# A change to a kernel

A Trainium2 kernel in raw Bass. Each change is traced through the code before it is run; then its result is given, and at the end why.

## The inputs

The reference program's inputs, by name, type and shape:

~~~text
L0_attn_x: float32 [8, 512, 128]
L0_attn_Wq: float32 [128, 128]
L0_attn_bq: float32 [128]
L0_attn_Wk: float32 [128, 128]
L0_attn_bk: float32 [128]
L0_attn_Wv: float32 [128, 128]
L0_attn_bv: float32 [128]
L0_attn_Wo: float32 [128, 128]
L0_attn_bo: float32 [128]
L0_ffn_Wqkv: float32 [6, 128, 3072]
L0_ffn_q_scale: float32 [6, 64]
L0_ffn_k_scale: float32 [6, 64]
L0_ffn_Wo: float32 [6, 1024, 128]
L0_ffn_ln_g: float32 [6, 128]
L0_ffn_ln_b: float32 [6, 128]
L0_ffn_W1: float32 [6, 128, 682]
L0_ffn_b1: float32 [6, 682]
L0_ffn_W2: float32 [6, 341, 128]
L0_ffn_b2: float32 [6, 128]
L1_attn_Wq: float32 [128, 128]
L1_attn_bq: float32 [128]
L1_attn_Wk: float32 [128, 128]
L1_attn_bk: float32 [128]
L1_attn_Wv: float32 [128, 128]
L1_attn_bv: float32 [128]
L1_attn_Wp: float32 [128, 128]
L1_attn_bp: float32 [128]
L1_ffn_W_r: float32 [128, 128]
L1_ffn_W_k: float32 [128, 128]
L1_ffn_W_v: float32 [128, 128]
L1_ffn_mu_r: float32 [128]
L1_ffn_mu_k: float32 [128]
~~~

## The kernel

This version passes the check below. Parts that the changes do not touch are left out, as marked.

~~~python
import math
from contextlib import ExitStack, contextmanager
import numpy as np
import concourse.bass as bass
from concourse import mybir
F32 = mybir.dt.float32
BF16 = mybir.dt.bfloat16
I32 = mybir.dt.int32
ALU = mybir.AluOpType
ACT = mybir.ActivationFunctionType
AX = mybir.AxisListType
D = 128
NB = 8
T = 512
NT = T // 128
LN_EPS = 1e-5
H = 16
HD = D // H
# ... lines 19 to 23 left out
DH = 64
# ... lines 25 to 27 left out
NC = 4
CH = H // NC
# ... lines 30 to 32 left out
MASKED = -1e37
# ... lines 34 to 42 left out
    def next(self, sem, n=1):
        count = self.used.get(sem.name, (sem, 0))[1] + n
        self.used[sem.name] = (sem, count)
        return count
# ... lines 47 to 74 left out
        last = nc.vector.scalar_tensor_tensor(out=y, in0=t, scalar=1.5, in1=y, op0=ALU.add, op1=ALU.mult)
# ... lines 76 to 78 left out
def layernorm_pass(nc, name, C, sem, src, xc, sq, dst_parts, arrived=None, added=None, loads=None, fills=None):
    with ExitStack() as ctx:
        def sb(n, shape, dt=F32):
            return ctx.enter_context(nc.sbuf_tensor(f"{name}_{n}", shape, dt))
# ... lines 83 to 109 left out
                nc.tensor.matmul(mean_ps[b % 2][:], C["inv"][:], src[:, b, :], start=True, stop=True).then_inc(mean_ready, 1)
# ... lines 111 to 135 left out
        def _(v):
            tally = Tally()
            def add(b):
# ... lines 139 to 149 left out
            nc.vector.tensor_scalar(var[:], var_ps[:], LN_EPS, None, ALU.add).then_inc(step, 1)
# ... lines 151 to 157 left out
def attention_pass(nc, name, C, x, w, rope, x_in=None, added=None):
    wq_d, bqkv_d, wk_d, wv_d, bv_d, wo_d, bo_d = w
    with ExitStack() as ctx:
        def sb(n, shape, dt=F32):
            return ctx.enter_context(nc.sbuf_tensor(f"{name}_{n}", shape, dt))
        sem = ctx.enter_context(semaphore_set(nc, name))
# ... lines 164 to 173 stand in the diff
        parts = sb("parts", [D, SPLIT, 2, T], BF16)
        left = sb("left", [D, 2, T])
        qs = [sb(f"qs{i}", [ROWS, H, T], BF16) for i in range(2)]
        ks = [sb(f"ks{i}", [ROWS, H, T], BF16) for i in range(2)]
        vt = [sb(f"vt{i}", [D, NT, H, VW]) for i in range(2)]
# ... lines 179 to 189 left out
        loaded_pe, loaded_act, loaded_dve = sem("wpe"), sem("wact"), sem("wdve")
        loaded_pool = sem("wpool")
        filled = sem("filled")
        arrived = None if x_in is None else [sem(f"x{i}") for i in range(4)]
        def loads(sp):
            if x_in is not None:
                for i in range(4):
                    sp.dma_start(x[:, 2 * i:2 * i + 2, :], x_in[:, 2 * i:2 * i + 2, :]).then_inc(arrived[i], 16)
            for dst, src in ((wq, wq_d), (wk, wk_d), (wv, wv_d), (wo, wo_d)):
# ... lines 199 to 205 stand in the diff
            sp.dma_start(bv[:], bv_d.partition_broadcast(D)).then_inc(loaded_dve, 16)
        def fills(pool):
            done = Tally()
            for i in range(2):
                nc.gpsimd.memset(ks[i][64:ROWS], 1.0).then_inc(filled, 1)
                pool.wait_ge(filled, done.next(filled))
                nc.gpsimd.memset(vt[i][:], 0.0).then_inc(filled, 1)
                pool.wait_ge(filled, done.next(filled))
                nc.gpsimd.memset(vt[i][:, :, :, HD:HD + 1], 1.0).then_inc(filled, 1)
                pool.wait_ge(filled, done.next(filled))
        layernorm_pass(nc, f"{name}_ln", C, sem, x, lambda b: xn[:, b, :], qk, lambda b: [(slice(0, D), xn[:, b, :])],
                       arrived=None if x_in is None else [arrived[b // 2] for b in range(NB)], added=added, loads=loads, fills=fills)
        pair = [ctx.enter_context(nc.psum_tensor(f"{name}_pair{i}", [D, 2, T], F32)) for i in range(2)]
        st = [ctx.enter_context(nc.psum_tensor(f"{name}_st{i}", [D, T], F32)) for i in range(3)]
        op = ctx.enter_context(nc.psum_tensor(f"{name}_o", [D, T], F32))
        xs_ready = sem("xs")
# ... lines 222 to 226 left out
        turned = sem("turned")
# ... lines 228 to 235 left out
        s_ready = sem("sready")
# ... lines 237 to 248 left out
        wo_ready = sem("wor")
        rows_used = sem("rowsused")
# ... lines 251 to 257 stand in the diff
            unit(1, 2, 1, 0, None)
            with eng.Fori(0, NB // 2 - 2) as i:
# ... lines 260 to 266 left out
        def _(sp):
            def unit(par, s, m, e, f):
                seen = Tally()
                def load_heads(half, p):
                    h = slice(8 * half, 8 * half + 8)
                    for i in range(SPLIT):
                        r = i * SPLIT * HD
                        sp.dma_start(ks[p][r:r + SPLIT * HD, h, :],
                                     scratch[p][1].rearrange("j (e h) t -> (j e) h t", e=HD)[:, h, :]).then_inc(qs_full[half], 16)
                        for j in range(SPLIT):
                            r = (i * SPLIT + j) * HD
                            sp.dma_start(qs[p][r:r + HD, h, :],
                                         scratch[p][0, i].rearrange("(e h) t -> e h t", e=HD)[:, h, :]).then_inc(qs_full[half], 16)
# ... lines 280 to 341 left out
        def _(act):
            act.wait_ge(loaded_act, 16)
            def unit(par, s, m, e, f):
# ... lines 345 to 360 left out
                for n in range(H):
# ... lines 362 to 368 left out
                    if n == (2 if rope is None else 1) and m is not None:
                        nc.scalar.activation(xs[:], xn[:, m, :], ACT.Copy).then_inc(xs_ready, 1)
                    if n == 3 and f is not None:
                        act.wait_ge(of_ps, seen.next(of_ps))
                        nc.scalar.activation(of[:], pair[0][:, 0, :], ACT.Copy).then_inc(of_ready, 1)
                    if n == QK_STEP and s is not None:
                        act.wait_ge(proj_ready, seen.next(proj_ready))
                        nc.scalar.activation(qk[:, 0, :], pair[0][:, 0, :], ACT.Identity, bias=bqk[:, 0:1])
                        nc.scalar.activation(qk[:, 1, :], pair[0][:, 1, :], ACT.Identity, bias=bqk[:, 1:2]).then_inc(qk_ready, 1)
# ... lines 378 to 386 left out
                seen.next(pv_done, before + (H - 2 if e is not None else 0))
                seen.settle(act)
# ... lines 389 to 395 stand in the diff
                    v.wait_ge(otr_ready, seen.next(otr_ready))
                    o = pair[1][:, 0, :].rearrange("p (t r c) -> p t r c", t=NT, r=4)
                    nc.vector.reciprocal(rsum[:], o[:, :, :, HD]).then_inc(dve_step, 1)
                    v.wait_ge(dve_step, seen.next(dve_step))
                    nc.vector.tensor_tensor(ot[:, :, 4 * HD * g:4 * HD * (g + 1)].rearrange("p t (r e) -> p t r e", r=4),
                                            o[:, :, :, 0:HD], rsum[:].unsqueeze(3).to_broadcast([D, NT, 4, HD]),
                                            ALU.mult).then_inc(pair_dve[1], 1)
# ... lines 403 to 412 left out
                def maxima(n, i):
# ... lines 414 to 420 stand in the diff
                    if m is not None:
# ... lines 422 to 424 left out
                    if m is not None and n == 3:
                        v.wait_ge(v_ready, seen.next(v_ready))
                        nc.vector.tensor_tensor(vt[par][:, :, :, 0:HD], pair[1][:, 0, :].rearrange("p (k h e) -> p k h e", k=NT, e=HD),
                                                bv[:].rearrange("p (h e) -> p h e", e=HD).unsqueeze(1).to_broadcast([D, NT, H, HD]),
                                                ALU.add).then_inc(pair_dve[1], 1)
                    if f is not None and n == 4:
                        v.wait_ge(wo_ready, seen.next(wo_ready))
                        nc.vector.scalar_tensor_tensor(out=x[:, f, :], in0=pair[1][:, 0, :], scalar=bo[:, 0:1], in1=x[:, f, :],
# ... lines 433 to 442 stand in the diff
                        maxima(n, 1)
                    if s is not None and n == split_slots[0]:
                        ready = qk_ready if rope is None else rotated
                        v.wait_ge(ready, seen.next(ready))
                    if s is not None:
                        for k, slot in enumerate(split_slots):
                            if slot == n:
                                split(k)
                seen.settle(v)
# ... lines 452 to 458 stand in the diff
                before = 0 if f is None else 4
                def read(i):
                    if due[i] is not None:
                        pe.wait_ge(due[i], seen.next(due[i]))
                    due[i] = None
                def claim(i, released_by):
                    read(i)
                    due[i] = released_by
# ... lines 467 to 480 left out
                def maxima(n, i):
# ... lines 482 to 486 left out
                    last.then_inc(s_ready, 1)
# ... lines 488 to 491 left out
                        last = nc.tensor.transpose(pair[1][:, 0, 128 * t:128 * t + 128], oe[:, 128 * t:128 * t + 128], C["ident"][:])
# ... lines 493 to 501 left out
                for n in range(H):
# ... lines 503 to 529 left out
                    if n == 4 and f is not None:
                        if m is None:
                            read(0)
                        claim(1, pair_dve[1])
# ... lines 534 to 546 stand in the diff
                        pv(n - 1, 1 - par, before + 4 * n)
                    if n == 1 and e is not None:
# ... lines 549 to 554 left out
                            last = nc.tensor.transpose(pair[0][:, 0, 128 * t:128 * t + 128], ot[:, t, :], C["ident"][:])
                        last.then_inc(of_ps, 1)
                    if n == QK_STEP and s is not None:
                        claim(0, pair_act)
                        nc.tensor.matmul(pair[0][:, 0, :], wq[:], xn[:, s, :], start=True, stop=True)
                        nc.tensor.matmul(pair[0][:, 1, :], wk[:], xn[:, s, :], start=True, stop=True).then_inc(proj_ready, 1)
# ... lines 561 to 574 left out
def local_stack(nc, C, xs, x, x_kept, A):
    with ExitStack() as ctx:
        def sb(n, shape, dt=F32):
            return ctx.enter_context(nc.sbuf_tensor(f"l_{n}", shape, dt))
# ... lines 579 to 581 left out
        wo, w1, w2 = sb("wo", [D, INNER // D, D]), sb("w1", [D, 2 * DI]), sb("w2", [D, 3, D])
        vec = sb("vec", [D, NVEC])
# ... lines 584 to 591 stand in the diff
        sq = [sb(f"sq{a}", [D, 2, T]) for a in range(2)]
        sqs = [sb(f"sqs{a}", [D, T]) for a in range(2)]
        qn, kn = sb("qn", [D, 2, T]), sb("kn", [D, 2, T])
        kbd = [sb(f"kbd{i}", [D, 2, KC]) for i in range(2)]
        norm = sb("norm", [D, NT * 2 * CH + NT])
# ... lines 597 to 600 left out
        NSS = NT * 2 * CH
# ... lines 602 to 608 left out
        va_all = sb("va", [D, NC, NT, CH * DH])
        va = [va_all[:, c] for c in range(NC)]
        ot = sb("ot", [D, INNER // D, T])
        xcn, fsq = sb("xcn", [D, T]), sb("fsq", [D, T])
        xng, xnf = fsq, xc
# ... lines 614 to 620 stand in the diff
        wqkv_full, qkvec_full, pbd_full = ([sem(f"{n}{i}") for i in range(2)] for n in ("wqkv_full", "qkvec_full", "pbd_full"))
        def load_early(sp, p, l):
            sp.dma_start(wqkv[p][:], A["wqkv"][l]).then_inc(wqkv_full[p], 16)
            sp.dma_start(qkvec[p][:], A["vec"][l][:, 0:4]).then_inc(qkvec_full[p], 16)
        def load_late(sp, l):
            sp.dma_start(wo[:], A["wo"][l]).then_inc(S["late_pe"], 16)
            sp.dma_start(w1[:], A["w1"][l]).then_inc(S["late_pe"], 16)
            sp.dma_start(w2[:], A["w2"][l]).then_inc(S["late_pe"], 16)
            sp.dma_start(vec[:], A["vec"][l]).then_inc(S["late_dve"], 16)
            sp.dma_start(vec_act[:], A["vec"][l]).then_inc(S["late_act"], 16)
        def loads(sp):
            sp.dma_start(x_kept, x[:]).then_inc(S["kept"], 16)
            sp.dma_start(p[:].rearrange("p a b -> p (a b)"), A["mask"]).then_inc(S["mask_full"], 16)
            sp.dma_start(block4[:], A["block4"]).then_inc(S["consts_pe"], 16)
            sp.dma_start(tab[:], A["tab"]).then_inc(S["consts_dve"], 16)
# ... lines 636 to 638 left out
        def fills(pool):
            done = Tally()
            nc.gpsimd.memset(xs[64:128, :, 0:1], 0.0).then_inc(S["filled"], 1)
# ... lines 642 to 648 stand in the diff
                pool.wait_ge(S["filled"], done.next(S["filled"]))
            for i in range(2):
                nc.gpsimd.memset(pbd[i][:], 0.0).then_inc(S["filled"], 1)
                pool.wait_ge(S["filled"], done.next(S["filled"]))
            pool.wait_ge(S["mask_full"], 16)
            nc.gpsimd.tensor_copy(mask[:], p[:].rearrange("p a b -> p (a b)").rearrange("p (a b) -> p a b", a=2)).then_inc(S["filled"], 1)
            pool.wait_ge(S["filled"], done.next(S["filled"]))
# ... lines 656 to 658 left out
        layernorm_pass(nc, "b_ln", C, sem, x, lambda b: centred_tokens[:, T * b:T * b + T], sq[0], skewed, loads=loads, fills=fills)
        R = [ctx.enter_context(nc.psum_tensor(f"l_r{i}", [D, 2, T], F32)) for i in range(4)]
# ... lines 661 to 676 left out
        def live(c, lag, b, prev):
            return b is not None if c >= lag else prev is not None
        @block.sync
        def _(sp):
            def body(par, l, start, b, prev):
# ... lines 682 to 687 left out
                for c in range(NC):
                    if live(c, 3, b, prev):
                        sp.wait_ge(S["pbd_free"], seen.next(S["pbd_free"]))
                        sp.wait_ge(S["pt_ready"], seen.next(S["pt_ready"]))
                        band, turned = pbd[c % 2], pt[c % 2]
# ... lines 693 to 713 left out
        def _(pool):
            def body(par, l, start, b, prev):
# ... lines 716 to 730 left out
                for c in range(NC):
# ... lines 732 to 738 left out
                    if b is not None:
                        pool.wait_ge(S["sq_ready"], seen.next(S["sq_ready"]))
                        nc.gpsimd.tensor_tensor(sqs[0][:], sq[0][:, 0, :], sq[0][:, 1, :], ALU.add)
                        nc.gpsimd.tensor_tensor(sqs[1][:], sq[1][:, 0, :], sq[1][:, 1, :], ALU.add).then_inc(S["sq_sum"], 1)
                        nc.gpsimd.engine_nop().then_inc(S["sq_free"], 1)
                        for a in range(2):
                            pool.wait_ge(S["rq_ready"], seen.next(S["rq_ready"]))
                            nc.gpsimd.tensor_tensor(u[buf][:, 2 * a, :], t[a][:, 0, :], t[a][:, 3, :], ALU.subtract)
                            nc.gpsimd.tensor_tensor(u[buf][:, 2 * a + 1, :], t[a][:, 2, :], t[a][:, 1, :], ALU.add).then_inc(S["ra_ready"], 1)
                    if c == NC - 1:
                        seen.settle(pool)
                    if live(c, 2, b, prev):
                        pool.wait_ge(S["rec_ready"], seen.next(S["rec_ready"]))
                        nc.gpsimd.tensor_tensor(p[:], p[:], srec[:].unsqueeze(2).to_broadcast([D, NT * CH, 2 * WIN]),
                                                ALU.mult).then_inc(S["pn_ready"], 1)
                seen.settle(pool)
            layers(pool, body)
# ... lines 756 to 761 stand in the diff
                if start and prev is not None:
                    act.sem_inc(S["late_act"], -16)
                if b is not None:
                    nc.scalar.activation(xc[:], xs[:, b, 0:T], ACT.Copy).then_inc(S["xc_ready"], 1)
                def seeds(lo, hi, wanted, ready):
# ... lines 767 to 781 stand in the diff
                        act.drain().then_inc(S["sq_ready"], 1)
                    if has_var:
                        act.wait_ge(S["centred"], seen.next(S["centred"]))
                        nc.scalar.activation(fsq[:], xcn[:], ACT.Square).then_inc(S["fsq_ready"], 1)
                    if has_ss and c == 3:
# ... lines 787 to 792 stand in the diff
                        act.drain().then_inc(S["r2_act"], 1)
                    def expand():
                        act.wait_ge(S["rn_ready"], seen.next(S["rn_ready"]))
                        nc.scalar.activation(rnx[:], rn[:, 0:NSS].unsqueeze(2).to_broadcast([D, NSS, HALF]), ACT.Copy)\
                            .then_inc(S["rnx_ready"], 1)
                    def place_upper_band():
                        act.wait_ge(S["pt_ready_act"], seen.next(S["pt_ready_act"]))
# ... lines 800 to 815 left out
                    if has_var:
                        act.wait_ge(S["xng_ready"], seen.next(S["xng_ready"]))
# ... lines 818 to 823 stand in the diff
                        cc = (c - 3) % NC
                        nc.scalar.activation(ot[:, 2 * cc:2 * cc + 2, :], R[1][:], ACT.Copy).then_inc(S["ot_ready"], 1)
                    if c == 3 and prev is not None:
# ... lines 827 to 833 stand in the diff
            layers(act, body)
        @block.vector
        def _(v):
            v.wait_ge(S["consts_dve"], 16)
            unread = {"ra": 0}
            def body(par, l, start, b, prev):
                seen = Tally()
# ... lines 841 to 849 left out
                def rotate(a):
# ... lines 851 to 860 left out
                    nc.vector.engine_nop().then_inc(S["r0_dve"] if a == 0 else S["r1_dve"], 1)
                def transpose_p(c):
                    if live(c, 3, b, prev):
                        v.wait_ge(S["pt_free"], seen.next(S["pt_free"]))
                        v.wait_ge(S["pn_ready"], seen.next(S["pn_ready"]))
                        nc.vector.transpose(pt[c % 2][:].rearrange("p a u i -> p u a i"),
                                            p[:].rearrange("p u (a j) -> p u a j", a=2)).then_inc(S["pt_ready"], 1)
                        nc.vector.engine_nop().then_inc(S["pt_ready_act"], 1)
                for c in range(NC):
# ... lines 870 to 873 left out
                    def read_norm():
                        v.wait_ge(S["ss_ready"], seen.next(S["ss_ready"]))
                        nc.vector.tensor_scalar(norm[:, 0:NSS], R[3][:, 0, 0:NSS], 1e-24, None, ALU.max).then_inc(S["norm_ready"], 1)
                        nc.vector.engine_nop().then_inc(S["norm_read"], 1)
# ... lines 878 to 880 left out
                    if c == 3 and prev is not None:
                        v.wait_ge(S["wo_ready"], seen.next(S["wo_ready"]))
                        nc.vector.tensor_tensor(xs[0:64, prev, 0:T], xs[0:64, prev, 0:T], R[2][0:64, 0, :], ALU.add).then_inc(S["step"], 1)
                        nc.vector.tensor_tensor(xs[64:128, prev, 1:T + 1], xs[64:128, prev, 1:T + 1], R[2][64:128, 0, :],
                                                ALU.add).then_inc(S["x_ready"], 1)
                        v.wait_ge(S["step"], seen.next(S["step"]))
                        v.wait_ge(S["mean_ready"], seen.next(S["mean_ready"]))
                        nc.vector.tensor_tensor(xcn[:], xs[:, prev, 0:T], R[2][:, 1, :], ALU.subtract).then_inc(S["centred"], 1)
                    if c == 3 and has_ss:
                        read_norm()
                    if has_var:
                        v.wait_ge(S["var_ready"], seen.next(S["var_ready"]))
                        nc.vector.tensor_scalar(norm[:, NSS:], R[3][:, 1, 0:NT], LN_EPS, None, ALU.add).then_inc(S["normv_ready"], 1)
                        nc.vector.engine_nop().then_inc(S["normv_read"], 1)
# ... lines 895 to 897 left out
                    if has_var:
                        v.wait_ge(S["bc_ready"], seen.next(S["bc_ready"]))
                        nc.vector.scalar_tensor_tensor(out=xng[:], in0=xcn[:], scalar=vec[:, 4:5], in1=R[2][:, 0, :],
                                                       op0=ALU.mult, op1=ALU.mult).then_inc(S["xng_ready"], 1)
                    if live(c, 2, b, prev):
                        v.wait_ge(S["s_ready"], seen.next(S["s_ready"]))
                        sc = R[3][:].rearrange("p a b -> p (a b)").rearrange("p (u k) -> p u k", k=2 * WIN)
                        nc.vector.tensor_reduce(out=smax[:], in_=sc, op=ALU.max, axis=AX.X).then_inc(S["step"], 1)
# ... lines 906 to 912 stand in the diff
                                                R[0][:, 1 - a, :].unsqueeze(1).to_broadcast([D, 2, T]), ALU.mult).then_inc(S[ready], 1)
                        nc.vector.engine_nop().then_inc(S["r0_dve_b"], 1)
# ... lines 915 to 920 left out
                    if live(c, 2, b, prev):
                        v.wait_ge(S["p_ready"], seen.next(S["p_ready"]))
                        nc.vector.tensor_reduce(out=ssum[:], in_=p[:], op=ALU.add, axis=AX.X).then_inc(S["step"], 1)
                        v.wait_ge(S["step"], seen.next(S["step"]))
                        nc.vector.reciprocal(srec[:], ssum[:]).then_inc(S["rec_ready"], 1)
                    if has_ss and c < 3:
                        scale_by_norm(0)
                    if c == 3:
                        if prev is not None:
# ... lines 930 to 936 stand in the diff
                            v.wait_ge(S["f_ready"], seen.next(S["f_ready"]))
                            nc.vector.scalar_tensor_tensor(out=xs[0:64, prev, 0:T], in0=R[2][0:64, 0, :], scalar=vec[0:64, 8:9],
                                                           in1=xs[0:64, prev, 0:T], op0=ALU.add, op1=ALU.add)
                            nc.vector.scalar_tensor_tensor(out=xs[64:128, prev, 1:T + 1], in0=R[2][64:128, 0, :], scalar=vec[64:128, 8:9],
                                                           in1=xs[64:128, prev, 1:T + 1], op0=ALU.add, op1=ALU.add).then_inc(S["ffn_done"], 1)
# ... lines 942 to 948 left out
        def _(pe):
# ... lines 950 to 956 stand in the diff
                    if prev is not None:
# ... lines 958 to 960 left out
                def read(i):
                    for n in due[i]:
                        pe.wait_ge(S[n], seen.next(S[n]))
                    due[i] = []
                def claim(i, *released_by):
                    read(i)
                    due[i] = list(released_by)
                def output_products(first, last):
                    for j in range(first, last):
                        product = nc.tensor.matmul(R[2][:, 0, :], wo[:, j, :], ot[:, j, :], start=(j == 0), stop=(j == INNER // D - 1),
                                                   skip_group_check=True)
                    return product
                for c in range(NC):
                    pv_before = live(c - 1, 3, b, prev) if c else prev is not None
                    has_ss, has_var = live(c, 1, b, prev), c == 3 and prev is not None
                    def sums_of_squares():
                        claim(3)
                        pe.wait_ge(S["sq_sum"], seen.next(S["sq_sum"]))
                        for k in range(NT):
# ... lines 980 to 988 stand in the diff
                        for half in range(2):
                            o = 2 * D * c + D * half
                            for n in due[0][:1]:
                                pe.wait_ge(S[n], seen.next(S[n]))
                            due[0] = due[0][1:]
# ... lines 994 to 996 left out
                    elif pv_before:
                        pe.drain().then_inc(S["pbd_free"], 1)
                        pe.drain().then_inc(S["pt_free"], 1)
# ... lines 1000 to 1008 left out
                    if c == 3 and prev is not None:
                        pe.wait_ge(S["x_ready"], seen.next(S["x_ready"]))
                        nc.tensor.matmul(R[2][:, 1, :], C["inv"][:], xs[:, prev, 0:T], start=True, stop=True).then_inc(S["mean_ready"], 1)
                    if c == 3 and has_ss:
                        sums_of_squares()
                    if has_var:
                        if not has_ss:
                            claim(3)
# ... lines 1017 to 1023 stand in the diff
                        if c == 0:
                            pe.wait_ge(S["xc_ready"], seen.next(S["xc_ready"]))
                        claim(2, "r2_act")
                        for k in range(NT):
                            o = 2 * INNER + CH * DH * c
                            last = nc.tensor.matmul(R[2][:, k // 2, 256 * (k % 2):256 * (k % 2) + 256], xc[:, 128 * k:128 * k + 128],
                                                    wqkv[par][:, o:o + CH * DH], start=True, stop=True)
                            if k < 2 and pv_before:
# ... lines 1032 to 1042 stand in the diff
                                    for pair in range(2):
                                        W, heads = 4 * g + w, slice(64 * pair, 64 * pair + 64)
                                        last = nc.tensor.matmul(R[3][32 * w:32 * w + 32, pair, 128 * g:128 * g + 128],
# ... lines 1046 to 1048 left out
                        last.then_inc(S["s_ready"], 1)
# ... lines 1050 to 1072 left out
                    if live(c, 3, b, prev):
# ... lines 1074 to 1077 left out
                        for bank in range(CH // 2):
                            for g in range(NT):
                                span = NT + 1 if g < NT - 1 else NT
                                for side in range(2):
                                    h, q = 2 * bank + side, 64 * side
                                    o = ((bank * NT + g) * 2 + side) * WIN
                                    last = nc.tensor.matmul(R[1][q:q + 64, bank, 128 * g:128 * g + WIN * span], va[cc][:, g, DH * h:DH * h + DH],
                                                            pbd[c % 2][:, 0:span, o:o + WIN], start=(g == 0), stop=(g == NT - 1),
                                                            skip_group_check=True)
                        last.then_inc(S["pv_ready"], 1)
                    if c == 3 and prev is not None:
# ... lines 1089 to 1096 stand in the diff
                                                 stop=True).then_inc(S["a_ready" if half else "g_ready"], 1)
                            o += n
                        seen.settle(pe)
                        for i, n in enumerate(FCH):
                            pe.wait_ge(S["h_ready"], seen.next(S["h_ready"]))
                            last = nc.tensor.matmul(R[2][:, 0, :], w2[0:n, i, :], hid[i][0:n, :], start=(i == 0), stop=(i == 2))
# ... lines 1103 to 1109 stand in the diff
                    for i in range(4):
                        read(i)
                seen.settle(pe)
            layers(pe, body, hinted=True)
def gated_mix_pass(nc, C, x, wr_d, wk_d, wv_d, mu_d, out):
    with ExitStack() as ctx:
        def sb(n, shape, dt=F32):
            return ctx.enter_context(nc.sbuf_tensor(f"d_{n}", shape, dt))
        sem = ctx.enter_context(semaphore_set(nc, "d"))
        xn = sb("xn", [D, NB, T + 1])
# ... lines 1120 to 1122 left out
        prev = [[sb(f"prev{p}{a}", [D, T]) for a in range(2)] for p in range(2)]
# ... lines 1124 to 1127 left out
        w_pe, w_pool, filled = sem("wpe"), sem("wpool"), sem("filled")
        prev_ready, mix_ready, r_ready, k_ready = sem("prev"), sem("mix"), sem("r"), sem("k")
# ... lines 1130 to 1135 left out
        def fills(pool):
            done = Tally()
            nc.gpsimd.memset(xn[:, :, 0:1], 0.0).then_inc(filled, 1)
# ... lines 1139 to 1213 left out
def make_constants(nc, C):
    with ExitStack() as ctx:
# ... lines 1216 to 1218 left out
        def _(pool):
            nc.gpsimd.memset(C["ident"][:], 0.0).then_inc(step, 1)
# ... lines 1221 to 1224 left out
def model(nc, A, out):
    with ExitStack() as ctx:
        C = {"ident": ctx.enter_context(nc.sbuf_tensor("ident", [D, D], F32)),
             "inv": ctx.enter_context(nc.sbuf_tensor("inv", [D, D], F32))}
# ... lines 1229 to 1232 left out
        xs = ctx.enter_context(nc.sbuf_tensor("xs", [D, NB, T + 1], F32))
        x = ctx.enter_context(nc.sbuf_tensor("x", [D, NB, T], F32))
        def stack_result(b):
            return [(slice(0, 64), xs[0:64, b, 0:T]), (slice(64, 128), xs[64:128, b, 1:T + 1])]
# ... lines 1237 to 1243 stand in the diff
    freqs = np.arange(n, dtype=np.float32)[:, None] * inv[None, :].astype(np.float32)
    return np.cos(freqs).astype(np.float32), np.sin(freqs).astype(np.float32)
def layouts(inputs):
    g = {k: np.asarray(v) for k, v in inputs.items()}
    col = lambda *v: np.ascontiguousarray(np.stack(v, axis=-1))
    a = {"x": np.ascontiguousarray(g["L0_attn_x"].reshape(NB * T, D).T)}
    by_place = np.arange(D).reshape(H, HD).T.reshape(-1)
    for n, p in ((0, "L0_attn_"), (1, "L1_attn_")):
        a[f"L{n}_wq"], a[f"L{n}_wk"], a[f"L{n}_wv"] = g[p + "Wq"][:, by_place], g[p + "Wk"][:, by_place], g[p + "Wv"]
        a[f"L{n}_bqk"] = col(g[p + "bq"], g[p + "bk"])[by_place]
        a[f"L{n}_bv"] = g[p + "bv"]
        a[f"L{n}_wo"] = g[p + ("Wo" if n == 0 else "Wp")]
# ... lines 1256 to 1266 stand in the diff
    a["wo"] = g["L0_ffn_Wo"].reshape(DEPTH, INNER // D, D, D).transpose(0, 2, 1, 3)
    a["w1"] = g["L0_ffn_W1"]
    w2 = np.zeros((DEPTH, 3 * D, D), np.float32)
    w2[:, :DI] = g["L0_ffn_W2"]
    a["w2"] = w2.reshape(DEPTH, 3, D, D).transpose(0, 2, 1, 3)
# ... lines 1272 to 1282 left out
    cos, sin = rope_tables(T, DH)
# ... lines 1284 to 1287 left out
    inv = (np.float32(1.0) / scale).astype(np.float32)
# ... lines 1289 to 1293 left out
    a["mask"] = np.concatenate([np.tile(m, (1, 2)) for m in tiles], axis=1).astype(np.float32) * np.float32(MASKED)
# ... lines 1295 to 1309 left out
~~~

## The check

Each version is built for the chip and then run in the instruction-level simulator with its race detector on. The run must end, and the outputs must be finite and agree with the reference within bounds. A version can fail by a data race, a semaphore race, a deadlock, NaN or inf, wrong values, a read of memory that it has not written, or a refusal by the build. The simulator fills memory that was never written with NaN and refuses most reads of bytes that still belong to an earlier tile.

## Change 1, to the kernel above

~~~diff
--- before.py
+++ after.py
@@ -164,10 +164,12 @@
         xn = sb("xn", [D, NB, T])
         wq, wk, wv, wo = sb("wq", [D, D]), sb("wk", [D, D]), sb("wv", [D, D]), sb("wo", [D, D])
         bqk = sb("bqk", [D, 2])
+        if rope is not None:
+            wq_pair, wk_pair, bqk_pair = sb("wqp", [D, D]), sb("wkp", [D, D]), sb("bqkp", [D, 2])
         bo = sb("bo", [D, 1])
         bv = sb("bv", [D, D])
         if rope is not None:
-            cos, sin, turn = sb("cos", [D, T]), sb("sin", [D, T]), sb("turn", [D, D])
+            cos, sin = sb("cos", [D, T]), sb("sin", [D, T])
             rs = sb("rs", [D, 2, T])
         xs = sb("xs", [D, T])
         qk = sb("qk", [D, 2, T])
@@ -199,7 +201,9 @@
                 sp.dma_start(dst[:], src).then_inc(loaded_pe, 16)
             sp.dma_start(bqk[:], bqkv_d).then_inc(loaded_act, 16)
             if rope is not None:
-                sp.dma_start(turn[:], rope[2]).then_inc(loaded_pe, 16)
+                sp.dma_start(wq_pair[:], rope[2]).then_inc(loaded_pe, 16)
+                sp.dma_start(wk_pair[:], rope[3]).then_inc(loaded_pe, 16)
+                sp.dma_start(bqk_pair[:], rope[4]).then_inc(loaded_dve, 16)
                 sp.dma_start(sin[:], rope[1]).then_inc(loaded_dve, 16)
                 sp.dma_start(cos[:], rope[0]).then_inc(loaded_pool, 16)
             sp.dma_start(bo[:], bo_d).then_inc(loaded_dve, 16)
@@ -251,7 +255,8 @@
         rparts_free = sem("rpfree")
         block = ctx.enter_context(nc.Block())
         SC = HD ** -0.5
-        QK_STEP, ROWS_STEP = (4, 9) if rope is None else (5, 8)
+        QK_STEP, ROWS_STEP = (4, 9) if rope is None else (4, 8)
+        PAIR_STEP = 2
         def program(eng, unit):
             unit(1, 0, None, None, None)
             unit(0, 1, 0, None, None)
@@ -389,7 +394,7 @@
             program(act, unit)
         @block.vector
         def _(v):
-            v.wait_ge(loaded_dve, 32 if rope is None else 48)
+            v.wait_ge(loaded_dve, 32 if rope is None else 64)
             def unit(par, s, m, e, f):
                 seen = Tally()
                 def normalise(g):
@@ -414,7 +419,7 @@
                     v.wait_ge(s_ready, seen.next(s_ready))
                     nc.vector.tensor_reduce(out=nmax[:, n, 2 * i:2 * i + 2], in_=pair[i][:], op=ALU.max,
                                             axis=AX.X, negate=True).then_inc(pair_dve[i], 1)
-                split_slots = (4, 5, 6, 7, 8) if rope is None else (8, 8, 9, 9, 9)
+                split_slots = (4, 5, 6, 7, 8) if rope is None else (6, 7, 7, 8, 9)
                 for n in range(H):
                     if n == H - 2:
                         seen.settle(v)
@@ -433,10 +438,11 @@
                                                        op0=ALU.add, op1=ALU.add).then_inc(pair_dve[1], 1)
                     if e is not None and n in (5, 9, 13):
                         normalise(n // 4 - 1)
-                    if s is not None and rope is not None and n == 6:
+                    if s is not None and rope is not None and n == PAIR_STEP:
                         v.wait_ge(turned, seen.next(turned))
                         for a in range(2):
-                            last = nc.vector.tensor_tensor(rs[:, a, :], pair[1][:, a, :], sin[:], ALU.mult)
+                            last = nc.vector.scalar_tensor_tensor(out=rs[:, a, :], in0=pair[1][:, a, :], scalar=bqk_pair[:, a:a + 1],
+                                                                  in1=sin[:], op0=ALU.add, op1=ALU.mult)
                         last.then_inc(sin_ready, 1)
                         v.drain().then_inc(pair_dve[1], 1)
                     if m is not None:
@@ -452,7 +458,7 @@
             program(v, unit)
         @block.tensor
         def _(pe):
-            pe.wait_ge(loaded_pe, 64 if rope is None else 80)
+            pe.wait_ge(loaded_pe, 64 if rope is None else 96)
             due = {0: None, 1: None}
             def unit(par, s, m, e, f):
                 seen = Tally()
@@ -534,13 +540,10 @@
                         nc.tensor.matmul(pair[1][:, 0, :], wo[:], of[:], start=True, stop=True).then_inc(wo_ready, 1)
                     if n in (5, 9, 13) and e is not None:
                         transposed_output()
-                    if n == 6 and rope is not None and s is not None:
-                        if m is None:
-                            read(0)
+                    if n == PAIR_STEP and rope is not None and s is not None:
                         claim(1, pair_dve[1])
-                        for a in range(2):
-                            last = nc.tensor.matmul(pair[1][:, a, :], turn[:], qk[:, a, :], start=True, stop=True)
-                        last.then_inc(turned, 1)
+                        nc.tensor.matmul(pair[1][:, 0, :], wq_pair[:], xn[:, s, :], start=True, stop=True)
+                        nc.tensor.matmul(pair[1][:, 1, :], wk_pair[:], xn[:, s, :], start=True, stop=True).then_inc(turned, 1)
                     if n == 0 and f is not None:
                         pv(H - 1, par, 4)
                     if n > 0 and e is not None:
@@ -584,8 +587,8 @@
         vec_act = sb("vec_act", [D, NVEC])
         tab = sb("tab", [D, 4, T])
         mask = sb("mask", [D, 2, T], BF16)
-        ident16 = sb("ident16", [D, D], BF16)
         block4 = sb("block4", [D, CH])
+        zeros = sb("zeros", [D, 2, NT * 2 * CH])
         xc = sb("xc", [D, T])
         t = [x[:, 4 * a:4 * a + 4, :] for a in range(2)]
         u = [sb(f"u{i}", [D, 4, T]) for i in range(2)]
@@ -614,7 +617,7 @@
         hid = [fsq, xcn, sb("hid2", [D, T])]
         names = ("late_pe late_act late_dve late_free wqkv_free qkvec_free consts_pe consts_dve xc_ready q_dve q_act k_dve k_act v_act sq_free "
                  "r2_act r0_dve r1_dve r3_dve rq_ready ra_ready sq_sum sq_ready ss_ready norm_read norm_ready seed_ready rn_ready var_ready normv_read normv_ready seedv_ready rnv_ready rnx_ready b_ready r0_dve_b "
-                 "qn_ready kn_ready kbd_full s_ready t_ready p_ready rec_ready pn_ready pt_ready pt_ready_act pt_free pbd_free "
+                 "mask_placed r3_touched r3_cleared qn_ready kn_ready kbd_full s_ready t_ready p_ready rec_ready pn_ready pt_ready pt_ready_act pt_free pbd_free "
                  "va_ready pv_ready ot_ready wo_ready x_ready mean_ready centred fsq_ready bc_ready xng_ready "
                  "xnf_ready g_ready a_ready gelu_ready h_ready f_ready ffn_done step pstep kept fetched mask_full filled").split()
         S = {n: sem(n) for n in names}
@@ -642,7 +645,7 @@
             pool.wait_ge(S["filled"], done.next(S["filled"]))
             nc.gpsimd.memset(seed_bias[:], BITS_BIAS).then_inc(S["filled"], 1)
             pool.wait_ge(S["filled"], done.next(S["filled"]))
-            nc.gpsimd.tensor_copy(ident16[:], C["ident"][:]).then_inc(S["filled"], 1)
+            nc.gpsimd.memset(zeros[:], 0.0).then_inc(S["filled"], 1)
             pool.wait_ge(S["filled"], done.next(S["filled"]))
             for i in range(2):
                 nc.gpsimd.memset(kbd[i][:], 0.0).then_inc(S["filled"], 1)
@@ -756,6 +759,8 @@
         @block.scalar
         def _(act):
             act.sem_inc(S["sq_free"], 1)
+            act.wait_ge(S["r3_touched"], 2)
+            nc.scalar.activation(R[3][:, :, 0:NSS], zeros[:], ACT.Copy).then_inc(S["r3_cleared"], 1)
             nc.scalar.preload_act_table_set("exp_and_others")
             def body(par, l, start, b, prev):
                 seen = Tally()
@@ -767,15 +772,22 @@
                     act.wait_ge(wanted, seen.next(wanted))
                     nc.scalar.activation(seed[:, lo:hi], norm[:, lo:hi].bitcast(I32), ACT.Exp, bias=seed_bias[:],
                                          scale=BITS_TO_LOG).then_inc(ready, 1)
+                def place_mask():
+                    nc.scalar.activation(R[3][:], mask[:], ACT.Copy).then_inc(S["mask_placed"], 1)
                 for c in range(NC):
                     has_ss, has_var = live(c, 1, b, prev), c == 3 and prev is not None
                     if has_ss and c < 3:
                         seeds(0, NSS, S["norm_ready"], S["seed_ready"])
+                        if not live(c, 2, b, prev):
+                            nc.scalar.activation(R[3][:, :, 0:NSS], zeros[:], ACT.Copy).then_inc(S["r3_cleared"], 1)
                     if b is not None:
                         act.wait_ge(S["sq_free"], seen.next(S["sq_free"]))
                         for half in range(2):
                             act.wait_ge(S["q_act"], seen.next(S["q_act"]))
                             nc.scalar.activation(sq[0][:, half, :], R[0][:, half, :], ACT.Square).then_inc(S["q_dve"], 1)
+                    if c < 3 and live(c, 2, b, prev):
+                        place_mask()
+                    if b is not None:
                         for half in range(2):
                             act.wait_ge(S["k_act"], seen.next(S["k_act"]))
                             nc.scalar.activation(sq[1][:, half, :], R[1][:, half, :], ACT.Square).then_inc(S["k_dve"], 1)
@@ -787,6 +799,8 @@
                         seeds(0, NSS, S["norm_ready"], S["seed_ready"])
                     if has_var:
                         seeds(NSS, NSS + NT, S["normv_ready"], S["seedv_ready"])
+                    if c == 3 and live(c, 2, b, prev):
+                        place_mask()
                     def copy_v():
                         act.wait_ge(S["v_act"], seen.next(S["v_act"]))
                         nc.scalar.activation(va[c], R[2][:].rearrange("p a (k f) -> p (a k) f", k=2), ACT.Copy).then_inc(S["va_ready"], 1)
@@ -818,6 +832,8 @@
                         nc.scalar.activation(xnf[:], xng[:], ACT.Identity, bias=vec_act[:, 9:10]).then_inc(S["xnf_ready"], 1)
                     if live(c, 2, b, prev):
                         act.wait_ge(S["t_ready"], seen.next(S["t_ready"]))
+                        if b is not None:
+                            nc.scalar.activation(R[3][:, :, 0:NSS], zeros[:], ACT.Copy).then_inc(S["r3_cleared"], 1)
                         nc.scalar.activation(p[:], p[:], ACT.Exp, scale=QK_SCALE).then_inc(S["p_ready"], 1)
                     if live(c, 3, b, prev):
                         act.wait_ge(S["pv_ready"], seen.next(S["pv_ready"]))
@@ -827,7 +843,7 @@
                         seen.settle(act)
                         for i, n in enumerate(FCH):
                             act.wait_ge(S["g_ready"], seen.next(S["g_ready"]))
-                            nc.scalar.activation(hid[i][0:n, :], R[(2, 3, 0)[i]][0:n, 0, :], ACT.Gelu,
+                            nc.scalar.activation(hid[i][0:n, :], R[(2, 1, 0)[i]][0:n, 0, :], ACT.Gelu,
                                                  bias=vec_act[0:n, 10 + i:11 + i]).then_inc(S["gelu_ready"], 1)
                         nc.scalar.preload_act_table_set("exp_and_others")
                 seen.settle(act)
@@ -906,7 +922,8 @@
                         v.wait_ge(S["step"], seen.next(S["step"]))
                         nc.vector.tensor_tensor(p[:], sc, smax[:].unsqueeze(2).to_broadcast([D, NT * CH, 2 * WIN]),
                                                 ALU.subtract).then_inc(S["t_ready"], 1)
-                        nc.vector.engine_nop().then_inc(S["r3_dve"], 1)
+                        if b is None:
+                            nc.vector.engine_nop().then_inc(S["r3_dve"], 1)
                     def scale_by_norm(a):
                         dst, ready = ((qn, "qn_ready"), (kn, "kn_ready"))[a]
                         nc.vector.tensor_tensor(dst[:], u[par1][:, 2 * a:2 * a + 2, :],
@@ -930,7 +947,7 @@
                             for i, n in enumerate(FCH):
                                 v.wait_ge(S["a_ready"], seen.next(S["a_ready"]))
                                 v.wait_ge(S["gelu_ready"], seen.next(S["gelu_ready"]))
-                                nc.vector.scalar_tensor_tensor(out=hid[i][0:n, :], in0=R[(2, 3, 0)[i]][0:n, 1, :],
+                                nc.vector.scalar_tensor_tensor(out=hid[i][0:n, :], in0=R[(2, 1, 0)[i]][0:n, 1, :],
                                                                scalar=vec[0:n, 5 + i:6 + i], in1=hid[i][0:n, :],
                                                                op0=ALU.add, op1=ALU.mult).then_inc(S["h_ready"], 1)
                             seen.settle(v)
@@ -950,7 +967,9 @@
             pe.sem_inc(S["pbd_free"], 2)
             pe.sem_inc(S["pt_free"], 2)
             pe.wait_ge(S["consts_pe"], 16)
-            due = {0: [], 1: [], 2: [], 3: []}
+            for bank in range(2):
+                nc.tensor.matmul(R[3][:, bank, :], C["inv"][:], xs[:, bank, 0:T], start=True, stop=True).then_inc(S["r3_touched"], 1)
+            due = {0: [], 1: [], 2: [], 3: ["r3_cleared"]}
             def body(par, l, start, b, prev):
                 seen = Tally()
                 if start:
@@ -980,9 +999,9 @@
                             for a in range(2):
                                 o = (k * 2 + a) * CH
                                 last = nc.tensor.matmul(R[3][:, 0, o:o + CH], sqs[a][:, 128 * k:128 * k + 128], block4[:],
-                                                        start=True, stop=True)
+                                                        start=False, stop=True, skip_group_check=True)
                         last.then_inc(S["ss_ready"], 1)
-                        due[3] = ["norm_read"]
+                        due[3] = ["norm_read"] if live(c, 2, b, prev) else ["norm_read", "r3_cleared"]
                     if has_ss and c < 3:
                         sums_of_squares()
                     if b is not None:
@@ -1017,7 +1036,7 @@
                         pe.wait_ge(S["fsq_ready"], seen.next(S["fsq_ready"]))
                         for k in range(NT):
                             last = nc.tensor.matmul(R[3][:, 1, k:k + 1], fsq[:, 128 * k:128 * k + 128], C["inv"][:, 0:1],
-                                                    start=True, stop=True)
+                                                    start=(b is None), stop=True, skip_group_check=True)
                         last.then_inc(S["var_ready"], 1)
                         due[3] = due[3] + ["normv_read"]
                     if b is not None:
@@ -1032,11 +1051,10 @@
                                 last.then_inc(S["pt_free" if k else "pbd_free"], 1)
                         last.then_inc(S["v_act"], 1)
                     if live(c, 2, b, prev):
-                        claim(3, "r3_dve")
+                        claim(3, "r3_cleared" if b is not None else "r3_dve")
                         pe.wait_ge(S["qn_ready"], seen.next(S["qn_ready"]))
                         pe.wait_ge(S["kbd_full"], seen.next(S["kbd_full"], 2 * CH * 16))
-                        for bank in range(2):
-                            nc.tensor.matmul(R[3][:, bank, :], ident16[:], mask[:, bank, :], start=True, stop=False, skip_group_check=True)
+                        pe.wait_ge(S["mask_placed"], seen.next(S["mask_placed"]))
                         for g in range(NT):
                             for half in range(2):
                                 for w in range(4):
@@ -1089,8 +1107,8 @@
                         pe.wait_ge(S["xnf_ready"], seen.next(S["xnf_ready"]))
                         o = 0
                         for i, n in enumerate(FCH):
-                            r = R[(2, 3, 0)[i]]
-                            claim((2, 3, 0)[i])
+                            r = R[(2, 1, 0)[i]]
+                            claim((2, 1, 0)[i])
                             for half in ((1, 0) if i == len(FCH) - 1 else (0, 1)):
                                 w = o if half else DI + o
                                 nc.tensor.matmul(r[0:n, half, :], w1[:, w:w + n], xnf[:], start=True,
@@ -1103,7 +1121,7 @@
                         last.then_inc(S["f_ready"], 1)
                         due[2] = ["ffn_done"]
                     if c == 3 and prev is None:
-                        for i in (0, 2, 3):
+                        for i in (0, 1, 2):
                             read(i)
                         due[2] = ["ffn_done"]
                 if b is None:
@@ -1237,7 +1255,7 @@
         attention_pass(nc, "a0", C, x, [A[k] for k in ("L0_wq", "L0_bqk", "L0_wk", "L0_wv", "L0_bv", "L0_wo", "L0_bo")], None, x_in=x_in)
         local_stack(nc, C, xs, x, x_kept, A)
         attention_pass(nc, "a1", C, x, [A[k] for k in ("L1_wq", "L1_bqk", "L1_wk", "L1_wv", "L1_bv", "L1_wo", "L1_bo")],
-                       (A["cos1"], A["sin1"], A["turn1"]), added=stack_result)
+                       (A["cos1"], A["sin1"], A["L1_wq_pair"], A["L1_wk_pair"], A["L1_bqk_pair"]), added=stack_result)
         gated_mix_pass(nc, C, x, A["d_wr"], A["d_wk"], A["d_wv"], A["d_mu"], x_out)
 def rope_tables(n, width):
     inv = np.float32(1.0) / np.float32(10000.0) ** (np.arange(0, width, 2, dtype=np.float32) / np.float32(width))
@@ -1256,11 +1274,12 @@
         a[f"L{n}_bo"] = g[p + ("bo" if n == 0 else "bp")].reshape(D, 1)
     cos, sin = rope_tables(T, HD)
     a["cos1"] = np.repeat(np.repeat(cos, 2, axis=1).T, H, axis=0)
-    a["sin1"] = np.repeat(np.repeat(sin, 2, axis=1).T, H, axis=0)
-    turn = np.zeros((D, D), np.float32)
-    for i in range(0, D, 2):
-        turn[i + 1, i], turn[i, i + 1] = -1.0, 1.0
-    a["turn1"] = turn[by_place][:, by_place]
+    sign = np.where(np.arange(HD) % 2 == 0, np.float32(-1.0), np.float32(1.0))
+    a["sin1"] = np.repeat((np.repeat(sin, 2, axis=1) * sign).T, H, axis=0)
+    partner = np.arange(D).reshape(HD // 2, 2, H)[:, ::-1].reshape(-1)
+    for n in ("L1_wq", "L1_wk"):
+        a[n + "_pair"] = a[n][:, partner]
+    a["L1_bqk_pair"] = a["L1_bqk"][partner]
     w = g["L0_ffn_Wqkv"]
     qk = w[:, :, :2 * INNER].reshape(DEPTH, D, 2, NC, CH, 2, HALF).transpose(0, 1, 2, 3, 5, 4, 6).reshape(DEPTH, D, 2 * INNER)
     a["wqkv"] = np.concatenate([qk, w[:, :, 2 * INNER:]], axis=2)
~~~

### Trace

1. Hunks in order.
 - SBUF: `turn` goes; `wq_pair`, `wk_pair` [D,D] and `bqk_pair` [D,2] come. Their loads go on `loaded_pe` (two) and `loaded_dve` (one).
 - `QK_STEP` for rope becomes 4 and `PAIR_STEP = 2` is new. DVE waits 64, PE waits 96. `split_slots` for rope becomes (6,7,7,8,9).
 - The DVE sine product moves from n==6 to n==2 as `scalar_tensor_tensor`. The PE turn products become projections of `xn` at n==2.
 - Local stack: `ident16` goes, `zeros` [D,2,32] comes, with semaphores `mask_placed`, `r3_touched`, `r3_cleared`.
 - ACT writes zeros and the mask into R[3]. The GELU input and the DVE gate move from R[3] to R[1].
 - `r3_dve` is incremented only for b None. PE touches R[3] first, then uses `start=False`; claims and the closing reads change.
 - Host tables: signed `sin1`, partner-permuted weights and bias.

2. Loads. PE: wq, wk, wv, wo give 64, plus two pairs 96, equal to the wait. DVE: `bqk_pair`, `sin`, `bo`, `bv` give 64, equal to the wait. SBUF growth is 520 bytes per partition in attention and zero locally, since `zeros` takes 2*32*4 = 256 bytes and `ident16` took 256.

3. Rope arithmetic. Old: out[i] = -qk[i+1], out[i+1] = qk[i], times sin. Place p is e*16+h. `np.arange(D).reshape(HD // 2, 2, H)[:, ::-1]` swaps e and its neighbour for each h. The sign is -1 for even e, and `np.repeat((...).T, H, axis=0)` puts it on row e*16+h. `ALU.add` then `ALU.mult` gives (projection + permuted bias)*signed sin, the same value. The instruction has one PSUM input, one SBUF input and a [P,1] fp32 scalar, which the Trainium skill's PSUM page permits.

4. Does n==2 upset the order on pair[1]? PE does `claim(1, pair_dve[1])` and two projections, then `turned`; DVE waits `turned`, multiplies, and `v.drain().then_inc(pair_dve[1], 1)` releases. The other printed special uses are n==3 (v), n==4 (wo) and 5, 9, 13 (normalise), so 2 is free. Both blocks keep their places among the printed conditional blocks of their loops, and DVE runs `maxima(n, 1)` after it as before.

5. The removed `read(0)` for m None: was it needed? It ordered the old read of `qk` behind ACT. The new operand is `xn[:, s, :]`, finished by the layernorm pass. In unit(1,0,None) `claim(0, pair_act)` at n==4 leaves one release pending; with the new order that matches the non-rope flow.

6. `qk` and `rs` reuse. ACT rewrites `qk` at n==4 after `proj_ready`, behind `claim(0, pair_act)`. In a unit with m this follows DVE's pair[0] release of the same unit, and DVE had finished the earlier splits by program order. `rs` is rewritten at n==2 of the next unit; DVE has already waited `rotated` in the previous one, so Pool has read `rs`. `sin_ready` may now precede `qk_ready`; the Pool code that consumes both is left out, so its separate wait on `qk_ready` stays unseen.

7. Are the written bits of R[3] set? The skill's PSUM page says ACT writes do not change them, and a matmul without `first_mm` adds where they are set. The prologue runs `nc.tensor.matmul(R[3][:, bank, :], C["inv"][:], xs[:, bank, 0:T], start=True` for both banks: 128 partitions by 512 columns, so every bit is set. `xs` was filled by the preceding layernorm pass, column 0 of its upper half by memset. ACT waits `r3_touched` at 2, then clears columns 0:32.

8. Does any later matmul clear those bits? The sums use `start=False`. The variance uses `start=(b is None)`, true only in the closing body. The FFN, whose matmuls have `start=True`, left R[3] for R[1]. The score product's start flag is in lines left out, but it previously accumulated onto a mask matmul with `stop=False`, as now onto the placed mask.

9. First body, b=0, prev None. c=0: no R[3] use. c=1: sums claim the prologue's `r3_cleared`, and due becomes `["norm_read", "r3_cleared"]`. ACT, after `norm_ready`, meets `if not live(c, 2, b, prev)` and clears. c=2: sums wait both; ACT places the mask after `norm_ready`; scores wait `mask_placed`; DVE reads and gives `t_ready`; ACT clears. c=3: sums wait that clear, then mask, scores, clear. ACT increments 1+1+1+1 = 4; PE consumes 3 and carries one.

10. Steady body. Each c does sums, norm read, mask, scores, softmax read, clear. PE takes one carried clear at c=0 and three more; ACT makes four; one is carried again. Bank 1 columns 0:4 for the variance were zeroed by the c=2 clear, as `R[3][:, :, 0:NSS]` covers both banks. At c=3 ACT waits `normv_ready` in `seeds(NSS, NSS + NT, ...)` before `place_mask()`, so the mask cannot overwrite the variance.

11. Closing body, b None. c=0: sums claim the last clear; mask; scores; claim is `r3_dve`. c=1: no sums; ACT places the mask only after its c=0 `t_ready` wait, by which time DVE has read both times; PE claims the first `r3_dve`. c=2: no scores. c=3: `if not has_ss: claim(3)` takes the second, and the variance starts fresh with `start=True`, overwriting mask data. Two increments meet two waits.

12. Bank conflicts and semaphore order. ACT's clear follows `t_ready`, after both DVE reads; PE's next R[3] write waits it. The mask follows the norm read, and PE waits it. `mask_placed` is raised again only after `t_ready` of the previous round, hence after PE's wait. The carried `r3_cleared` at PE's settle: FFN `claim(1)`, or `read(1)` when prev is None, takes the releases of R[1], and ACT's c=3 `ot` copy comes after that clear.

13. FFN on R[1]. At c=3 PE runs its pv product, then the FFN claims 2, 1, 0. ACT copies `ot` from R[1] before its GELU loop, so the claim can be met without a cycle. Reuse: DVE waits `a_ready` and `gelu_ready`, reads half 1 and gives `h_ready`; PE waits each `h_ready` before leaving the FFN, so both halves of R[1] are read before the next key projection. The first body's `for i in (0, 1, 2): read(i)` empties due[1], matching the steady body; due[3] is `["r3_cleared"]` in both.

14. Deadlock at place_mask: for c<3 it sits after q squares, before k squares, and has no wait of its own; PE issues q, k and v before waiting it. The prologue wait is met by PE after `consts_pe`, loaded earlier. The operands `mask` and `zeros` were filled by Pool in the layernorm pass; fp32 PSUM output suits ACT.

15. Weighing. No fault is found in the printed lines. The riskiest access is the score product accumulating onto ACT-written mask data; it is closed by the full-bank `start=True` touch and by `pe.wait_ge(S["mask_placed"], ...)`. The residual risk is Pool's unseen wait for `qk_ready`, and unseen users of R[3]. The forecast is a pass.

Verdict before the run: it passes the check (chance of passing: 77 in 100).

### Result

The version passed the check. It also gave the right result on a Trainium2 chip.

## Why change 1 passed

A near version failed with a data race:

~~~text
RaceCondition: Single-core race (core 0)
READ(l_zeros) without proper synchronization with prior op WRITE(l_zeros) which is DVE instruction #441, but this READ is only synchronized with DVE instructions through #440.
Prior Instruction I-8020 : DVE Memset out=[dt.float32@l_zeros_set:[[64, 128], [1, 64]]] mode=Const constant=0 
Current Instruction I-6866 : ACT Activation wait:S[l_r3_touched]>=2 out=[dt.float32@l_r3_set:[[1024, 128], [512, 2], [1, 32]]] in=[dt.float32@l_zeros_set:[[64, 128], [1, 64]], 0, 1, 0] func=ActivationFunctionType.Copy  update:S[l_r3_cleared]++1
~~~

From that version to this one:

~~~diff
--- before.py
+++ after.py
@@ -851,5 +851,4 @@
         @block.vector
         def _(v):
-            nc.vector.memset(zeros[:], 0.0)
             v.wait_ge(S["consts_dve"], 16)
             unread = {"ra": 0}
~~~

The change moves the mask and the clearing of R[3] from PE products to ACT writes, so it could most easily have broken on what ACT reads and on whether PE then adds to it. The Trainium skill's PSUM page says ACT and DVE writes leave the written bits alone, and that a matmul without `first_mm` adds only where they are set. The prologue products into both banks of R[3] with `start=True` set them over all 512 columns. ACT waits `act.wait_ge(S["r3_touched"], 2)` before clearing, and PE takes `r3_cleared` and `mask_placed` before adding.

The clear's source, `zeros`, is filled only by `nc.gpsimd.memset(zeros[:], 0.0)` in `fills`, followed by a wait on `filled`, and handed to the layernorm pass that precedes this block.

The near version also has `nc.vector.memset(zeros[:], 0.0)` at the head of the vector program, with no increment. The message names that memset, I-8020, and the ACT read of `l_zeros`, I-6866, whose only wait is on `l_r3_touched`, a semaphore PE raises. Nothing orders DVE instruction #441 before the read. Without that line, the early Pool fill is the only write.

The trace in hindsight. Steps 7 and 14 decided it: 7 sets the written bits before ACT's clear, and 14 gives Pool's earlier fill of `zeros`, though without quoting its line. Steps 9 to 11 recount correctly: four clears per steady body, one carried, and two `r3_dve` increments met by two claims in the closing body. The totals 64, 96 and 256 bytes also hold.

Step 6 left Pool's `qk_ready` wait open, and step 8 left the score product's start flag unseen; the pass and the right chip result settle that both work in this version. Step 4's release order and step 14's operand order partly rest on left-out lines.

To carry over. When a change adds an ACT read of a constant buffer at the head of a block, find every write of that buffer and check that each is ordered before the read, by a semaphore the reader waits on or, for an engine's memset like the Pool fill here (not a DMA load), by an earlier pass.
